# A change to a kernel

A Trainium2 kernel in Tile. Each change is traced through the code before it is run; then its result is given, and at the end why.

## The inputs

From the reference program:

~~~python
kernel_name = 'mk_recurrent_d1_jaxref_r4_2a51d3'
~~~

The reference program's inputs, by name, type and shape:

~~~text
L0_attn_x: float32 [8, 512, 512]
L0_attn_Wq: float32 [512, 256]
L0_attn_Wk: float32 [512, 256]
L0_attn_Wkg1: float32 [512, 16]
L0_attn_Wkg2: float32 [16, 256]
L0_attn_bkg2: float32 [256]
L0_attn_Wv: float32 [512, 512]
L0_attn_Wg: float32 [512, 512]
L0_attn_bg: float32 [512]
L0_attn_Wo: float32 [512, 512]
L0_attn_ln1_w: float32 [512]
L0_attn_ln2_w: float32 [512]
L0_attn_W1: float32 [512, 1408]
L0_attn_W3: float32 [512, 1408]
L0_attn_W2: float32 [1408, 512]
L0_ffn_U: float32 [8, 512, 64]
L0_ffn_V: float32 [8, 64, 512]
L0_ffn_W1: float32 [512, 512]
L0_ffn_b1: float32 [512]
L0_ffn_W2: float32 [512, 8]
L0_ffn_b2: float32 [8]
~~~

## The kernel

This version passes the check below. Parts that the changes do not touch are left out, as marked.

~~~python
import math
from contextlib import ExitStack
import numpy as np
import concourse.bass as bass
import concourse.tile as tile
from concourse import mybir
from concourse.bass import ds
from concourse._compat import with_exitstack
F32 = mybir.dt.float32
F32R = mybir.dt.float32r
BF16 = mybir.dt.bfloat16
I32 = mybir.dt.int32
# ... lines 13 to 15 left out
PSUM = bass.MemoryType.PSUM
DRAM = bass.MemoryType.DRAM
P = 128
NB = 8
L = 512
D = 512
NCH = NB * L // P
NBLK = NCH // 2
KC = D // P
DQ = 256
NH = 16
HD = 32
NR = 16
NE = 8
FF = 1408
NF = FF // P
# ... lines 32 to 43 left out
):
# ... lines 45 to 64 left out
    const = ctx.enter_context(tc.tile_pool(name="const", bufs=1))
# ... lines 66 to 69 left out
    mask, ln2 = cb[:, :P], cb[:, P + DQ :]
# ... lines 71 to 78 left out
    flag = const.tile([1, 1], F32, name="flag")
    flag_i = const.tile([1, 1], I32, name="flag_i")
    def run(sch):
        sch.sort(key=lambda e: e[0])
        with tc.manual_schedule():
            for _, fn in sch:
                fn()
    w2ctx = ExitStack()
    w2p = w2ctx.enter_context(tc.tile_pool(name="w2p", bufs=1, side="right", reuse_waits="tile"))
# ... lines 88 to 91 left out
    def load_w2(sch, t, step, pl):
# ... lines 93 to 97 left out
        def dma():
            r["raw"] = pl.tile([P, D], F32, tag="raw", name="raw", bufs=4)
            sync.dma_start(out=r["raw"], in_=src[k * P : (k + 1) * P, :])
        def scale():
            if sc is not None:
                dve.tensor_scalar(r["raw"], r["raw"], sc[:, k : k + 1], None, ALU.mult)
# ... lines 104 to 113 left out
            dve.tensor_tensor(lo, r["raw"], hi.bitcast(F32), ALU.subtract)
        sch.append((t, dma))
        for d, fn in ((13.8, scale), (19.2, mean), (19.5, center), (21.2, lambda: act.copy(hi, r["raw"])), (23.3, split)):
# ... lines 117 to 119 left out
    a2 = p1.enter_context(tc.tile_pool(name="a2", bufs=2))
    psT = p1.enter_context(tc.tile_pool(name="psT", bufs=2, space=PSUM))
    psM = p1.enter_context(tc.tile_pool(name="psM", bufs=4, space=PSUM))
    psS = p1.enter_context(tc.tile_pool(name="psS", bufs=2, space=PSUM))
    T1 = 25.45
    def bank(pl, name):
        return pl.tile([P, 512], F32, tag="b", name=name)
# ... lines 127 to 138 left out
    def weight_ops(sch):
        raws = {}
        def dma(src, w, k, tag):
            def go():
                if tag == "rr":
                    if k % 2 == 0:
                        raws["rr"] = a2.tile([P, 2, 512], F32, tag=tag, name="raw", bufs=1)
                    r = raws["rr"][:, k % 2]
                else:
                    r = a2.tile([P, 512], F32, tag=tag, name="raw", bufs=4 if tag == "raw" else 2)
# ... lines 149 to 153 left out
        def lo(w, k):
            return lambda: dve.tensor_tensor(w[1][:, k], raws[id(w), k], w[0][:, k].bitcast(F32), ALU.subtract)
        def lo_f1(w, k):
            e = pool if k > 1 else dve
            return lambda: e.tensor_tensor(w[1][:, k], raws[id(w), k], w[0][:, k].bitcast(F32), ALU.subtract)
# ... lines 159 to 164 left out
        def qk_lo(w, k):
            def go():
                for q, sc in ((0, ln1), (1, ln1k)):
                    c = slice(q * DQ, (q + 1) * DQ)
                    dve.scalar_tensor_tensor(w[1][:, k, c], raws[id(w), k][:, c], sc[:, k : k + 1],
                                             w[0][:, k, c].bitcast(F32), ALU.mult, ALU.subtract)
            return go
        for src, w, tags, td, th, tl, fh, fl in (
            (F1, F1w, ("raw",) * 4, -29.0, (-14.2, -14.1, -13.0, -12.8), (-13.0, -12.4, -12.9, -12.75), hi, lo_f1),
            (Wqk, QKw, ("va", "va", "rr", "rr"), -28.4, (0.5, 1.9, 3.3, 3.6), (1.1, 2.5, 3.65, 3.8), qk_hi, qk_lo),
            (VT, Vw, ("vh", "vh", "vl", "vl"), -20.0, (5.0, 7.0, 7.1, 7.2), (7.145, 7.146, 7.18, 7.2), hi, lo),
            (Ur, Uw, ("raw",) * 4, -6.0, (T1 + 4.0, T1 + 5.2, T1 + 6.6, T1 + 7.4), (T1 + 4.6, T1 + 5.8, T1 + 7.2, T1 + 8.0), hi, lo),
        ):
            for k in range(KC):
                sch.append((td + 0.1 * k, dma(src, w, k, tags[k])))
                sch.append((th[k], fh(w, k)))
                sch.append((tl[k], fl(w, k)))
# ... lines 182 to 185 left out
        def g1l():
            dve.tensor_tensor(g1st[:, :, :, 1, :], b3(g1raw), g1st[:, :, :, 0, :].bitcast(F32), ALU.subtract)
        def f2s():
            act.copy(f2st[:, :, 0, :], f2raw)
            dve.tensor_tensor(f2st[:, :, 1, :], f2raw, f2st[:, :, 0, :].bitcast(F32), ALU.subtract)
            act.copy(g2st, g2raw[:96])
            dve.tensor_tensor(g2st[64:96], g2raw[64:96], g2st[64:96].bitcast(F32), ALU.subtract)
        sch.append((-29.4, lambda: sync.dma_start(out=ca, in_=pk_a)))
        sch.append((-28.5, lambda: sync.dma_start(out=cc, in_=pk_c)))
        sch.append((-18.0, lambda: sync.dma_start(out=cb, in_=pk_b)))
        sch.append((-7.0, lambda: dve.tensor_scalar(ln1k, ln1, KSCALE, None, ALU.mult)))
        sch.append((-0.9, lambda: act.copy(ones2, ones[:2, :96])))
        sch.append((-14.5, g1s))
        sch.append((-13.1, g1l))
        sch.append((-1.0, f2s))
    def ffn_block(sch, b, B):
# ... lines 202 to 204 left out
        def at(o, fn, o_end=None, o_beg=None, o_b1=None):
            if end and o_end is not None:
                o = o_end
            if b == 0 and o_beg is not None:
                o = o_beg
            if b == 1 and o_b1 is not None:
                o = o_b1 - T1
            sch.append((base + o, fn))
        r2b = r2_all[:, 2 * b : 2 * b + 2]
        def x_load():
            c["x"] = []
            for j in range(2):
# ... lines 217 to 219 left out
                c["x"].append(xt)
        def x_stats(js):
# ... lines 222 to 230 left out
            dve.tensor_scalar(c["ve"][:, s], c["mv"][:, s, 1], EPS, None, ALU.add)
# ... lines 232 to 234 left out
        def x_norm(js):
            for j in js:
                dve.tensor_scalar(c["x"][j], c["x"][j], c["mv"][:, j, 0:1], c["rs"][:, j : j + 1],
                                  ALU.subtract, ALU.mult)
        def x_ve():
# ... lines 240 to 242 left out
            dve.tensor_scalar(t, t, EPS, None, ALU.add)
# ... lines 244 to 248 left out
        def r2_lo():
            dve.tensor_tensor(c["r2s"][:, :, 1], r2b, c["r2s"][:, :, 0].bitcast(F32), ALU.subtract)
# ... lines 251 to 282 left out
        def trans(key, src, j):
            def go():
                pt = c[key, j] = bank(psT, "p" + key)
                s = c[src][j]
                for k in range(KC):
                    nc.tensor.transpose(pt[:, k * P : (k + 1) * P], s[:, k * P : (k + 1) * P], ident)
            return go
# ... lines 290 to 296 left out
        def x_lo(j):
            def go():
                s = slice(j * P, (j + 1) * P)
                dve.tensor_tensor(c["xl"][:, :, s], c["xT", j].rearrange("p (k t) -> p k t", k=KC),
                                  c["xh"][:, :, s].bitcast(F32), ALU.subtract)
            return go
        for j in range(2):
            at(-T1 + 15.95 + 0.44 * j, trans("xT", "x", j), None, -13.25 + 0.1 * j, 11.3 + 0.01 * j)
# ... lines 305 to 319 left out
        def z1l():
            dve.tensor_tensor(c["zs"][32:64], c["zf"][32:64], c["zs"][32:64].bitcast(F32), ALU.subtract)
# ... lines 322 to 325 left out
        for e in range(KC):
            def h_mm(e=e):
# ... lines 328 to 330 left out
                if e % 2 == 0:
                    c["ph"] = bank(psM, "ph")
# ... lines 333 to 336 left out
            def h_relu(e=e):
                c["hr", e] = a2.tile([P, 2 * P], F32, tag="hr", name="hr")
                act.activation(c["hr", e], c["ph", e], AF.Relu, bias=b1c[:, e : e + 1], scale=1.0)
            def h_hi(e=e):
                act.copy(c["hh"][:, e], c["hr", e])
            def h_lo(e=e):
                dve.tensor_tensor(c["hl"][:, e], c["hr", e], c["hh"][:, e].bitcast(F32), ALU.subtract)
# ... lines 344 to 352 left out
        def z_min():
            c["z"] = a2.tile([P, 2, 2, P], F32, name="z", bufs=1)
            for y in range(2):
                dve.tensor_scalar(c["z"][:, y].rearrange("p j t -> p (j t)"), c["pz"][:, y * 2 * P : (y + 1) * 2 * P],
                                  bkc[:, y : y + 1], 0.0, ALU.add, ALU.min)
        def z_abs():
            c["zt"] = a2.tile([P, 4, P], F32, tag="zt", name="zt", bufs=1)
            for y in range(2):
                act.activation(c["zt"][:, 2 * y : 2 * y + 2].rearrange("p j t -> p (j t)"),
                               c["pz"][:, y * 2 * P : (y + 1) * 2 * P], AF.Abs, bias=bkc[:, y : y + 1], scale=1.0)
        def z_exp():
            act.activation(c["zt"], c["zt"], AF.Exp, scale=-1.0)
        def z_g():
            z = c["z"] = c["z"].rearrange("p y j t -> p (y j) t")
            dve.tensor_tensor(z, z, c["zt"], ALU.subtract)
        def z_tot():
            z = c["z"]
            t = a2.tile([P, 4], F32, name="ztot", bufs=1)
            dve.tensor_reduce(t, z, AX.X, ALU.add)
            dve.scalar_tensor_tensor(z[:, :, 0], t, -0.5, z[:, :, 0], ALU.mult, ALU.add)
        def z_cum():
            c["cu"] = a2.tile([P, 4, P], F32, tag="zt", name="cu", bufs=1)
            for m in range(4):
                dve.tensor_tensor_scan(c["cu"][:, m], ones, c["z"][:, m], 0.0, ALU.mult, ALU.add)
# ... lines 377 to 384 left out
        def lg_mm():
            pl = c["pl"] = bank(psS, "pl")
            for k in range(KC):
                w = f2st[:, k].rearrange("p a e -> p (a e)")
                mm(pl[:16, : 2 * P], w, c["hh"][:, k], start=(k == 0), stop=False)
                mm(pl[:16, : 2 * P], w, c["hl"][:, k], start=False, stop=(k == KC - 1))
        def lg_copy():
            c["lg"] = a2.tile([16, 2 * P], F32, name="lg", bufs=1)
            act.copy(c["lg"], c["pl"][:16, : 2 * P])
# ... lines 394 to 400 left out
        def lg_max():
            l2 = c["l2"]
            al = c["al"] = a2.tile([P, 2, NE], F32, name="al")
            dve.tensor_tensor(al, l2[:, :, 0, :], l2[:, :, 1, :], ALU.add)
            dve.tensor_tensor(al, al, b2c[:, None, :].to_broadcast([P, 2, NE]), ALU.add)
            m = c["m"] = a2.tile([P, 2], F32, name="smx")
            dve.tensor_reduce(m, al, AX.X, ALU.max)
            dve.tensor_tensor(al, al, m[:, :, None].to_broadcast([P, 2, NE]), ALU.subtract)
        def lg_sum():
            al, m = c["al"], c["m"]
            dve.tensor_reduce(m, al, AX.X, ALU.add)
# ... lines 412 to 420 left out
        def qk_mm(a):
            ps = c["pqk", a] = bank(psM, "pqk")
# ... lines 423 to 427 left out
        def e_exp():
            for nm, sc in (("ep", 1.0 / 16.0), ("em", -1.0 / 16.0)):
                c[nm] = a2.tile([P, 2, 2, P], F32, name=nm, bufs=1)
                act.activation(c[nm].rearrange("p y j t -> p (y j) t"), c["cu"], AF.Exp, scale=sc)
# ... lines 432 to 442 left out
        def sp_1():
            c["rr"] = a2.tile([P, 2, 512], F32, tag="rr", name="rr", bufs=1)
            dve.tensor_tensor(c["rr"], qkv(), c["sp"][:, :, 0], ALU.subtract)
            dve.tensor_copy(c["sp"][:, :, 1], c["rr"])
        def sp_2():
            pool.tensor_tensor(c["sp"][:, :, 2], c["rr"], c["sp"][:, :, 1], ALU.subtract)
# ... lines 449 to 479 left out
        for j in range(2):
            def vx_mm(j=j):
                ps = c["pvx", j] = bank(psM, "pvx")
# ... lines 483 to 494 left out
            def v_lo(j=j):
                c["vl", j] = a2.tile([P, KC, P], F32R, tag="vl", name="vl")
                dve.tensor_tensor(c["vl", j], c["vT", j].rearrange("p (k t) -> p k t", k=KC),
                                  c["vh", j].bitcast(F32), ALU.subtract)
            def f_mm(j=j):
                ps = c["pf", j] = bank(psM, "pf")
# ... lines 501 to 511 left out
            at(T1 + 6.1 + 0.44 * j, trans("vT", "va", j), 21.2 + 0.01 * j)
# ... lines 513 to 518 left out
    sch, B = [], {}
# ... lines 520 to 524 left out
    def steepness():
# ... lines 526 to 529 left out
        dve.tensor_reduce(flag, pt[:1, :P], AX.X, ALU.min)
        dve.tensor_scalar(flag, flag, DECAY_MIN, None, ALU.is_lt)
        dve.tensor_tensor(ee_all, e_all[:, : NCH - 1], e_all[:, 1:], ALU.mult)
    sch.append(((NBLK - 1) * T1 + 27.0, steepness))
    def warm_up():
        z = a2.tile([P, 2 * P], F32, tag="hr", name="warm")
        dve.memset(z, 0.0)
        zb = z.bitcast(BF16)
        ps = bank(psM, "warm")
        for _ in range(12):
            mm(ps, zb[:, :P], zb, start=True, stop=True)
    sch.append((-30.0, warm_up))
    run(sch)
    p1.close()
    p3x = ExitStack()
    p3a = p3x.enter_context(tc.tile_pool(name="p3a", bufs=1, reuse_waits="tile"))
    p2 = ExitStack()
# ... lines 547 to 554 stand in the diff
    T2 = 12.8
    X = NCH * T2
    def gla_chunk(sch, i, C):
        c = C[i] = {}
        first = i % 4 == 0
        last = i % 4 == 3
        r2 = r2_all[:, i : i + 1]
        r2sq = r2sq_all[:, i : i + 1]
        base = i * T2
        v3 = lambda t: t.rearrange("p (h e) -> p h e", e=HD)
        def at(o, fn, o_end=None, o_pre=None):
            if i == NCH - 1 and o_end is not None:
                o = o_end
            if i == NCH - 2 and o_pre is not None:
                o = o_pre
            sch.append((base + o, fn))
        def load_x():
            c["xn"] = a2.tile([P, D], F32, tag="xn", name="xn", bufs=4)
            sync.dma_start(out=c["xn"], in_=xn_d[i])
        def load_s():
            c["ks"] = a2.tile([96, NE, 2, P], BF16, tag="ks", name="ks", bufs=2)
            c["qs"] = a2.tile([96, NE, 2, P], BF16, tag="qs", name="qs", bufs=2)
            v = sp_d[i // 2][i % 2].rearrange("s a (c h) y t -> s a c (h y t)", c=NR)
            for dst, a, slots in ((c["ks"], 1, KSLOT), (c["qs"], 0, QSLOT)):
                n = 0
                for s0, step, cnt in slots:
                    src = v[s0 : s0 + cnt, a] if step else v[s0 : s0 + 1, a].to_broadcast([cnt, NR, 2 * NE * P])
                    sync.dma_start(out=dst[n * NR : (n + cnt) * NR].rearrange("p h y t -> p (h y t)"), in_=src)
                    n += cnt
        def load_k():
            if not last:
                c["kt"] = a2.tile([P, DQ], F32, tag="kt", name="kt", bufs=2)
                sync.dma_start(out=c["kt"], in_=kt_d[i // 2][i % 2])
            if not first:
                c["qc"] = a2.tile([P, 2, P], F32, tag="qc", name="qc", bufs=2)
                sync.dma_start(out=c["qc"], in_=qc_d[i // 2][i % 2])
        at(-T2 + (-5.0 if i == 1 else 3.0), load_x)
        at(-T2 + 4.5, load_s)
        at(-T2 + 6.5, load_k)
        def trans(src):
            def go():
                c["pt"] = psT.tile([P, 512], F32, tag="b", name="pt")
                for k in range(KC):
                    nc.tensor.transpose(c["pt"][:, k * P : (k + 1) * P], c[src][:, k * P : (k + 1) * P], ident)
            return go
        def thi(key, bufs):
            def go():
                c[key + "h"] = a2.tile([P, KC, P], F32R, tag=key + "h", name=key + "h", bufs=bufs)
                act.copy(c[key + "h"], c["pt"].rearrange("p (k t) -> p k t", k=KC))
            return go
        def tlo(key, bufs):
            def go():
                c[key + "l"] = a2.tile([P, KC, P], F32R, tag=key + "l", name=key + "l", bufs=bufs)
                dve.tensor_tensor(c[key + "l"], c["pt"].rearrange("p (k t) -> p k t", k=KC),
                                  c[key + "h"].bitcast(F32), ALU.subtract)
            return go
        def proj(key, x, w):
            def go():
                ps = c[key] = psM.tile([P, 512], F32, tag="b", name=key)
# ... lines 614 to 616 left out
        at((6.3, 2.65, 4.85, 6.52, 6.55, 9.1)[min(i, 5)] - T2, trans("xn"))
        at((6.9, 3.22, 4.9, 6.53, 8.1, 9.6)[min(i, 5)] - T2, thi("x", 2))
        at((7.5, 3.23, 5.95, 6.9, 8.56, 10.6)[min(i, 5)] - T2, tlo("x", 2))
        at(0.0, proj("pv", "x", w2t["v"]))
        def v_a():
            c["v"] = a2.tile([P, D], F32, tag="v", name="v")
            act.activation(c["v"], c["pv"], AF.Copy, scale=r2sq)
        def v_b():
            c["vs"] = a2.tile([P, 3, D], BF16, tag="vs", name="vs", bufs=2)
            act.activation(c["vs"][:, 0], c["pv"], AF.Copy, scale=r2sq)
        def v_c():
            c["rv"] = a2.tile([P, D], F32, tag="rv", name="rv")
            dve.tensor_tensor(c["rv"], c["v"], c["vs"][:, 0], ALU.subtract)
# ... lines 630 to 633 left out
        at((4.0, 10.0, 8.1, 8.1, 10.15)[min(i, 4)], lambda: pool.tensor_tensor(c["vs"][:, 2], c["rv"], c["vs"][:, 1], ALU.subtract), 10.0)
        for y in range(2):
            def sc(y=y):
                ps = c["psc", y] = psC.tile([P, NE, P], F32, tag="b", name="psc")
# ... lines 638 to 643 left out
                c["at", y] = a2.tile([P, 3, NE, P], BF16, tag="at", name="at", bufs=3)
                act.copy(c["at", y][:, 0], c["am", y])
            def rr(y=y):
                (pool if i > 1 or (i, y) == (1, 0) else dve).tensor_tensor(c["am", y], c["am", y], c["at", y][:, 0], ALU.subtract)
            def a1(y=y):
                act.copy(c["at", y][:, 1], c["am", y])
            def a3(y=y):
                dve.tensor_tensor(c["at", y][:, 2], c["am", y], c["at", y][:, 1], ALU.subtract)
# ... lines 652 to 658 left out
        def g_a():
            c["gt"] = a2.tile([P, D], F32, tag="gt", name="gt", bufs=2)
            dve.scalar_tensor_tensor(c["gt"], c["pg"], r2, bgc, ALU.mult, ALU.add)
        at((8.53, 11.0, 6.95, 8.53)[min(i, 3)], g_a)
        at(11.9 if i else T2 + 7.15, lambda: act.activation(c["gt"], c["gt"], AF.Silu))
        if not last:
            def kvm():
                c["pk"] = psK.tile([P, 2, DQ], F32, tag="b", name="pk")
# ... lines 667 to 671 left out
            def kvs():
                if not first:
                    dve.tensor_tensor(c["kv"], c["kv"], C[i - 1]["Sn"], ALU.add)
            def kvn():
                c["Sn"] = a2.tile([P, 2, DQ], F32, tag="S", name="S", bufs=2)
                for y in range(2):
                    act.activation(c["Sn"][:, y], c["kv"][:, y], AF.Copy, scale=ee_all[:, i, y : y + 1])
            at(9.55, kvm)
            at(T2 + 0.9, kve)
            at(T2 + 1.5, kvs)
            at(T2 + (2.1, 6.06, 5.6, 2.1)[min(i, 3)], kvn)
        def inter():
            if not first:
                for y in range(2):
                    mm(c["po"][:, y, :, 0], c["qc"][:, y], C[i - 1]["Sn"][:, y].rearrange("p (h e) -> p h e", e=HD),
                       start=False, stop=True, skip_group_check=True)
        def av(y):
            def go():
                if y == 0:
                    c["po"] = psO.tile([P, 2, NE, 2, HD], F32, tag="b", name="po")
                a, vs = c["at", y], c["vs"]
                for hh in range(NE):
                    h = y * NE + hh
                    cs = slice(h * HD, (h + 1) * HD)
                    o = c["po"][:, y, hh]
# ... lines 697 to 699 left out
                for hh in range(NE):
                    cs = slice((y * NE + hh) * HD, (y * NE + hh + 1) * HD)
                    mm(c["po"][:, y, hh, 0], a[:, 0, hh], vs[:, 2, cs], start=False, stop=first and hh == NE - 1,
                       skip_group_check=True)
            return go
        at(T2 + 3.5, av(0), T2 + 1.0)
        at(T2 + 4.4, av(1), T2 + 1.9)
        at(T2 + 5.65, inter, T2 + 2.8)
        def n_o1():
            c["o1"] = a2.tile([P, 2, NE, HD], F32, tag="o1", name="o1")
            act.activation(c["o1"], c["po"][:, :, :, 1], AF.Copy, scale=r2)
        def n_oc():
            c["oc"] = a2.tile([P, D], F32, tag="oc", name="oc")
            dve.scalar_tensor_tensor(c["oc"].rearrange("p (y h e) -> p y h e", y=2, h=NE), c["po"][:, :, :, 0], r2, c["o1"],
                                     ALU.mult, ALU.add)
        def n_sq():
            c["sq"] = a2.tile([P, D], F32, tag="o1", name="sq")
            act.activation(c["sq"], c["oc"], AF.Square)
        def n_yg():
            c["yg"] = a2.tile([P, D], F32, tag="yg", name="yg")
            dve.tensor_tensor(c["yg"], c["oc"], c["gt"], ALU.mult)
        def n_vr():
            c["vr"] = a2.tile([P, NH], F32, tag="vr", name="vr", bufs=2)
            dve.tensor_reduce(c["vr"], v3(c["sq"]), AX.X, ALU.add)
            dve.tensor_scalar(c["vr"], c["vr"], 1.0 / HD, EPS, ALU.mult, ALU.add)
        def n_rs():
            c["rs"] = a2.tile([P, NH], F32, tag="rs", name="rs", bufs=2)
            pool.tensor_tensor(c["rs"], c["vr"], neghalf, ALU.pow)
        def n_y():
            c["y"] = c["yg"]
            pool.tensor_tensor(v3(c["y"]), v3(c["yg"]), c["rs"][:, :, None].to_broadcast([P, NH, HD]), ALU.mult)
        at(T2 + (6.55 if i else 4.45), n_o1, T2 + 3.7)
        at(T2 + (7.1 if i else 4.6), n_oc, T2 + 4.2)
        at(T2 + (8.0 if i else 5.915), n_sq, T2 + 4.8)
        at(T2 + (7.7 if i else 10.905), n_yg, T2 + 4.8)
# ... lines 735 to 743 stand in the diff
                c["x2"] = p3a.tile([P, D], F32, tag="mx", name="x2", bufs=2)
            else:
                c["x2"] = a2.tile([P, D], F32, tag="x2", name="x2")
            dve.tensor_tensor(c["x2"], c["pw"], c["xn"], ALU.add)
        def x2_store():
# ... lines 749 to 759 stand in the diff
    NSB = 4
    TA, TW = 9.1, 5.22
    TB = NF * (TA + TW)
    base3 = X + 17.5
    d2p = {}
    SLOT = {"A11": 2, "A12": 3, "A22": 1, "S1": 4, "S2": 5, "S3": 6, "S4": 7}
    HOME = {"A11": "wvh", "S2": "wvl", "A12": "wgh", "S3": "wgl", "A22": "woh", "S4": "wol"}
    ORDER = ("A11", "S2", "A12", "S3", "S1", "A22", "S4")
    BM = {"B22": 0, "B11": 1, "B21": 2, "T1": 3, "T2": 4, "T3": 5, "T4": 6}
    rows128 = lambda d, i: d[i * P : (i + 1) * P, :]
    S, Bm = [{} for _ in range(NSB)], {}
    def x_prep(sch, s, times, dS):
        c = S[s]
        c["R"] = {}
        def x_load(t):
            def go():
                c["mx", t] = p3a.tile([P, D], F32, tag="mx", name="mx", bufs=2)
                sync.dma_start(out=c["mx", t], in_=x2_d[8 * s + t])
            return go
        def x_sq(t):
            def go():
                c["ms", t] = p3a.tile([P, 1], F32, tag="ms", name="ms", bufs=2)
                if t % 4 not in c["R"]:
                    c["R"][t % 4] = p3a.tile([P, 8, 2, P], F32, tag="R", name="R", bufs=4)
                sq = c["R"][t % 4][:, 4:6].rearrange("p a b t -> p (a b t)")
                act.activation(sq, c["mx", t], AF.Square, accum_out=c["ms", t])
            return go
        def x_ms(t):
            return lambda: dve.tensor_scalar(c["ms", t], c["ms", t], 1.0 / D, EPS, ALU.mult, ALU.add)
        def x_r(t):
            return lambda: pool.tensor_tensor(c["ms", t], c["ms", t], neghalf[:, :1], ALU.pow)
        def x_n(t):
            return lambda: dve.tensor_scalar(c["mx", t], c["mx", t], c["ms", t], None, ALU.mult)
        def x_T(t):
            def go():
                pt = c["mpt", t] = (d2p["T"].tile([P, 512], F32, tag="T", name="mpt") if s else psT.tile([P, 512], F32, tag="b", name="mpt"))
                for k in range(KC):
                    nc.tensor.transpose(pt[:, k * P : (k + 1) * P], c["mx", t][:, k * P : (k + 1) * P], ident)
            return go
        def x_R(t):
            def go():
                r = c["R"][t % 4][:, 2:4] if t < 4 else c["R"][t % 4][:, 0:2]
                r = r.rearrange("p a b t -> p (a b) t")
                for k in range(KC):
                    act.activation(r[:, k], c["mpt", t][:, k * P : (k + 1) * P], AF.Copy, scale=ln2[:, k : k + 1])
            return go
        def x_S(p, n):
            def go():
                r = c["R"][p]
                o, a, b, op = ((4, 0, 1, ALU.add), (6, 2, 0, ALU.subtract), (5, 4, 2, ALU.subtract), (7, 3, 5, ALU.subtract))[n]
                dve.tensor_tensor(r[:, o], r[:, a], r[:, b], op)
            return go
        for n, t in enumerate((0, 4, 1, 5, 2, 6, 3, 7)):
            for u, fn in zip(times(n), (x_load(t), x_sq(t), x_ms(t), x_r(t), x_n(t), x_T(t), x_R(t))):
                sch.append((u, fn))
            if t > 3:
                for i, d in enumerate(dS):
                    sch.append((u + d, x_S(t - 4, i)))
    def a_conv(sch, s, m, p, th, tl, eng):
        c = S[s]
        r = lambda: c["R"][p][:, SLOT[m]]
        cs = slice(p * P, (p + 1) * P)
        def hi():
            if m not in c:
                pl, tag = (w2p, HOME[m]) if m in HOME else (p3a, "S1")
                c[m] = pl.tile([P, 2, 2, 512], F32R, tag=tag, name=m)
            act.copy(c[m][:, 0, :, cs], r())
        def lo():
            eng.tensor_tensor(c[m][:, 1, :, cs], r(), c[m][:, 0, :, cs].bitcast(F32), ALU.subtract)
        sch.append((th, hi))
        sch.append((tl, lo))
    def b_ops(sch, g, times):
# ... lines 832 to 845 stand in the diff
            dve.tensor_tensor(t[:, 2], w[:, 1], w[:, 0], ALU.subtract)
            dve.tensor_tensor(t[:, 1], w[:, 1], t[:, 0], ALU.subtract)
            dve.tensor_tensor(t[:, 3], w[:, 3], t[:, 1], ALU.subtract)
        def part(n):
            return (c["raw"][:, 1:], slice(0, 3)) if n == 0 else (c["t"], slice(3, 7))
        def hi(n):
            def go():
                if n == 0:
                    pl = d2p["d2"] if g % 2 else p3a
                    for j in "hl":
                        c[j] = pl.tile([P, 7, 2 * P], F32R, tag=f"b{j}{g % 2}", name=f"b{j}")
                src, s = part(n)
                act.copy(c["h"][:, s], src)
            return go
        def lo(n):
            def go():
                src, s = part(n)
                pool.tensor_tensor(c["l"][:, s], src, c["h"][:, s].bitcast(F32), ALU.subtract)
            return go
# ... lines 865 to 871 stand in the diff
                if a == "A11":
                    e["X"] = psK.tile([P, 512], F32, tag="b", name="X")
# ... lines 874 to 880 stand in the diff
                    ah, al = c[a][:, 0, k], c[a][:, 1, k]
                    mm(o, bh, ah, start=start and k == 0, stop=False, skip_group_check=True)
                    mm(o, bh, al, start=False, stop=False, skip_group_check=True)
# ... lines 884 to 890 stand in the diff
        def p1c():
            act.copy(tmp("P1"), e["X"])
        def u2():
            dve.tensor_tensor(tmp("U2"), e["P1"], e["Y"], ALU.add)
        def sa1():
            if f == 0:
                c["u"] = d2p["d2"].tile([P, NF, 2, 512], F32, tag="u", name="u")
            act.activation(u(0), e["X"], AF.Silu)
        def u3():
            dve.tensor_tensor(tmp("U3"), e["P1"], e["Y"], ALU.add)
        def c22():
            dve.tensor_tensor(e["U3"], e["U3"], e["Z"], ALU.add)
        def c21():
            dve.tensor_tensor(e["P1"], e["P1"], e["Y"], ALU.add)
        def sa2():
            act.activation(u(1), e["P1"], AF.Silu)
        def c12():
# ... lines 908 to 950 stand in the diff
            return go
        for o, fn in ((-TW, w_dma), (-3.6, w_hi), (-3.0, w_lo), (-TW + 0.1, u_hi(0)), (-TW + 0.2, u_lo(0)), (-2.5, u_hi(1)),
                      (-2.4, u_lo(1)), (0.0, wo(0)), (2.6, wo(1))):
            sch.append((t0 + o, fn))
    def f_ops(sch, s, t, tl, tw):
        c = S[s]
        i = 8 * s + t
        end = s == NSB - 1
        e = {}
        def f_load():
            if t % 2 == 0:
                c["fr"] = p3a.tile([P, 4, 512], F32, tag="R", name="fr", bufs=4)
            k = 2 * (t % 2)
            e["xg"], e["fg"] = c["fr"][:, k], c["fr"][:, k + 1]
            e["fx"] = p3a.tile([P, D], F32, tag="mx", name="fx", bufs=2)
            sync.dma_start(out=e["xg"], in_=x2_d[i])
            sync.dma_start(out=e["fg"], in_=f_d[i])
            sync.dma_start(out=e["fx"], in_=rows128(x_f, i))
        def f_silu():
            act.activation(e["fg"], e["fg"], AF.Silu)
        def f_mul():
            pool.tensor_tensor(e["xg"], e["xg"], e["fg"], ALU.mult)
            pool.tensor_tensor(e["xg"], e["xg"], e["fx"], ALU.add)
        def f_o():
            dve.tensor_tensor(e["fg"], c["po", t], e["fg"], ALU.mult)
        def f_s():
            (dve if end and t > 5 else pool).tensor_tensor(e["xg"], e["xg"], e["fg"], ALU.add)
        def f_st():
            sync.dma_start(out=rows128(out_f, i), in_=e["xg"])
        for u, fn in ((tl, f_load), (tl + 3.3, f_silu), (tl + 3.9, f_mul), (tw - 5.2 + 0.65 * (t + 1), f_o),
                      (tw - 4.6 + 0.65 * (t + 1), f_s), (tw - 3.0 + (1.25 if not end else 0.65) * (t + 1), f_st)):
# ... lines 982 to 1015 stand in the diff
    steep = nc.values_load(flag_i[0:1, 0:1], min_val=0, max_val=1)
    with tc.If(steep > 0):
        with ExitStack() as ps:
            exact_path(ps, tc, x, Wqk, Wkg1, Wkg2, bkg2, Wv, Wg, bg, Wo, W123, c_ind,
                       f_all, ident, ln1, ln1k, ln2, bd, neghalf, out)
def exact_path(ctx, tc, x, Wqk, Wkg1, Wkg2, bkg2, Wv, Wg, bg, Wo, W123, c_ind,
               f_all, ident, ln1, ln1k, ln2, bd, neghalf, out):
    nc = tc.nc
    sync, act, dve, pool, mm = nc.sync, nc.scalar, nc.vector, nc.gpsimd, nc.tensor.matmul
    wp = ctx.enter_context(tc.tile_pool(name="xw", bufs=1))
    sb = ctx.enter_context(tc.tile_pool(name="xs", bufs=1))
    tp = ctx.enter_context(tc.tile_pool(name="xt", bufs=2))
    psA = ctx.enter_context(tc.tile_pool(name="xpa", bufs=4, space=PSUM))
    psO = ctx.enter_context(tc.tile_pool(name="xpo", bufs=1, space=PSUM))
    def bank():
        return psA.tile([P, 512], F32, tag="b", name="xb")
    def load(src, n, scale, name):
        w = wp.tile([P, KC, n], F32, name=name)
        sync.dma_start(out=w, in_=src.rearrange("(k p) n -> p k n", p=P))
        if scale is not None:
            for k in range(KC):
                dve.tensor_scalar(w[:, k], w[:, k], scale[:, k : k + 1], None, ALU.mult)
# ... lines 1038 to 1053 left out
    w13 = wp.tile([P, 2, NF, KC, P], F32, name="xw13")
    w2 = wp.tile([P, NF, D], F32, name="xw2")
    for f in range(NF):
# ... lines 1057 to 1060 left out
    for k in range(KC):
        dve.tensor_scalar(w13[:, :, :, k], w13[:, :, :, k], ln2[:, k : k + 1], None, ALU.mult)
# ... lines 1063 to 1078 left out
    with tc.For_i(0, NB, 1) as b:
# ... lines 1080 to 1084 left out
        for t in range(4):
# ... lines 1086 to 1093 left out
            dve.tensor_scalar(r[:, 0:1], mv[:, 1:2], EPS, None, ALU.add)
# ... lines 1095 to 1097 left out
            dve.tensor_scalar(r[:, 1:2], r[:, 1:2], EPS, None, ALU.add)
            rsqrt(r[:, 1:2], 1)
            dve.tensor_scalar(xt, xt, mv[:, 0:1], r[:, 0:1], ALU.subtract, ALU.mult)
# ... lines 1101 to 1111 left out
        po = [psO.tile([P, 512], F32, tag=f"o{t}", name=f"xo{t}") for t in range(4)]
        for y in range(2):
# ... lines 1114 to 1120 left out
            dve.tensor_scalar(z, pz, bkc[:, y : y + 1], None, ALU.add)
            act.activation(aT, z, AF.Abs)
            act.activation(aT, aT, AF.Exp, scale=-1.0)
            act.activation(aT, aT, AF.Ln, bias=1.0)
            dve.scalar_tensor_tensor(aT, z, 0.0, aT, ALU.min, ALU.subtract)
            act.activation(aT, aT, AF.Exp, scale=1.0 / 16.0)
            for eh in range(2):
# ... lines 1128 to 1133 left out
                for el in range(NR):
# ... lines 1135 to 1140 left out
                    dve.tensor_tensor_scan(sc, aT, kv, 0.0, ALU.mult, ALU.add)
                    dve.tensor_tensor(sc, sc, qT, ALU.mult)
                    for t in range(4):
                        o = po[t].rearrange("p (y h e) -> p y h e", y=2, h=NE)[:, y, :, e]
# ... lines 1145 to 1147 left out
        for t in range(4):
# ... lines 1149 to 1152 left out
            dve.tensor_tensor(gt, pg, bgc, ALU.add)
            act.activation(gt, gt, AF.Silu)
            pv = po[t].rearrange("p (h e) -> p h e", e=HD)
            mu = tp.tile([P, NH], F32, name="xmu")
            dve.tensor_reduce(mu, pv, AX.X, ALU.add)
            dve.tensor_scalar(mu, mu, 1.0 / HD, None, ALU.mult)
            oc = tp.tile([P, NH, HD], F32, tag="kv", name="xoc")
            dve.tensor_tensor(oc, pv, mu[:, :, None].to_broadcast([P, NH, HD]), ALU.subtract)
            sq = tp.tile([P, NH, HD], F32, tag="sc", name="xsq")
            dve.tensor_tensor(sq, oc, oc, ALU.mult)
            dve.tensor_reduce(mu, sq, AX.X, ALU.add)
            dve.tensor_scalar(mu, mu, 1.0 / HD, EPS, ALU.mult, ALU.add)
# ... lines 1165 to 1173 left out
            dve.tensor_tensor(xs[:, t], pw, xs[:, t], ALU.add)
# ... lines 1175 to 1177 left out
            dve.tensor_scalar(ms, ms, 1.0 / D, EPS, ALU.mult, ALU.add)
# ... lines 1179 to 1182 left out
        for f in range(NF):
# ... lines 1184 to 1190 left out
            for t in range(4):
                mm(pm[t], u[:, t * P : (t + 1) * P], w2[:, f], start=(f == 0), stop=(f == NF - 1))
        for t in range(4):
# ... lines 1194 to 1200 left out
            dve.tensor_tensor(s, pm[t], s, ALU.add)
            dve.tensor_tensor(s, s, ft, ALU.mult)
            dve.tensor_tensor(s, s, xt, ALU.add)
            sync.dma_start(out=ob[rows, :], in_=s)
_CHP = np.arange(DQ).reshape(2, NE, NR).transpose(0, 2, 1).reshape(-1)
def _prepare(inputs):
# ... lines 1207 to 1218 left out
    w123 = [A(n).reshape(KC, P, NF, P).transpose(2, 1, 0, 3).reshape(NF, P, KC * P) for n in ("W3", "W1")]
    return {
# ... lines 1221 to 1229 left out
        "W123": np.concatenate(w123 + [A("W2").reshape(NF, P, D)], axis=2),
        "Ur": Fn("U").transpose(0, 2, 1).reshape(D, D),
        "VT": Fn("V").reshape(D, D).T,
# ... lines 1233 to 1235 left out
        "pk_c": np.concatenate([ones, np.tile(g2, (P // NR, 1)), bk.reshape(2, P).T, rows(Fn("b1")), rep(Fn("b2")),
# ... lines 1237 to 1239 left out
def kernel(**inputs):
# ... lines 1241 to 1245 left out
    for name, a in _prepare(inputs).items():
        a = np.ascontiguousarray(a)
        arrays[f"in_{name}_dram"] = a
        args.append(nc.dram_tensor(f"in_{name}_dram", a.shape, mybir.dt.from_np(a.dtype), kind="ExternalInput").ap())
    args.append(nc.dram_tensor("out_0_dram", (NB, L, D), F32, kind="ExternalOutput").ap())
# ... lines 1251 to 1254 left out
~~~

## The check

Each version is built for the chip and then run in the instruction-level simulator with its race detector on. The run must end, and the outputs must be finite and agree with the reference within bounds. A version can fail by a data race, a semaphore race, a deadlock, NaN or inf, wrong values, a read of memory that it has not written, or a refusal by the build. The simulator fills memory that was never written with NaN and refuses most reads of bytes that still belong to an earlier tile. Tile gives a tile its slot at its first write; tiles of one tag take their slots in the order in which the code first writes them, while other ready work may be reordered; a deadlock over slots is found when the kernel is built. The race detector takes semaphore waits and drains, with what follows from them, as order. Queue order serves between TensorE's matmuls and transposes, except in the row-tile case below; on another engine it does not order a compute instruction's write after an earlier compute instruction's read, whatever the distance. It also counts as data races, when nothing orders them, two engines on one PSUM bank and 32-partition quadrant, reads included; two matmuls from different row tiles of one tiling mode into one bank and quadrant; and two Pool instructions in which different Q7 cores both read or both write the same 16 partitions, the cores being counted from each operand's start partition. A wait on an engine's compute instruction covers its earlier compute instructions. Most reads of SBUF or PSUM bytes last written under another tensor's name are refused, padding included.

## Change 1, to the kernel above

~~~diff
--- before.py
+++ after.py
@@ -547,8 +547,8 @@
     a2 = p2.enter_context(tc.tile_pool(name="b2", bufs=1, reuse_waits="tile"))
     psK = p3x.enter_context(tc.tile_pool(name="qsK", bufs=1, space=PSUM, reuse_waits="tile"))
     psM = p3x.enter_context(tc.tile_pool(name="qsM", bufs=2, space=PSUM, reuse_waits="tile"))
+    psC = p3x.enter_context(tc.tile_pool(name="qsC", bufs=1, space=PSUM, reuse_waits="tile"))
     psT = p2.enter_context(tc.tile_pool(name="qsT", bufs=1, space=PSUM, reuse_waits="tile"))
-    psC = p2.enter_context(tc.tile_pool(name="qsC", bufs=1, space=PSUM, reuse_waits="tile"))
     psO = p2.enter_context(tc.tile_pool(name="qsO", bufs=1, space=PSUM, reuse_waits="tile"))
     bdv = bd.rearrange("p h e -> p (h e)")[:, None, :].to_broadcast([P, 2, DQ])
     maskb = mask[:, None, :].to_broadcast([P, NE, P])
@@ -735,9 +735,9 @@
         at(T2 + (8.55 if i else 5.955), n_vr, T2 + 5.4)
         at(T2 + (10.05 if i else 10.05), n_rs, T2 + 6.1)
         at(T2 + (10.1 if i else 10.91), n_y, T2 + 9.1)
-        at(2 * T2 + (6.0, 5.7, 5.7, 2.6)[min(i, 3)], trans("y"), T2 + 11.8, 2 * T2 + 3.6)
-        at(2 * T2 + (6.05, 6.0, 6.0, 3.8)[min(i, 3)], thi("y", 1), T2 + 12.3, 2 * T2 + 4.3)
-        at(2 * T2 + (6.1, 6.3, 6.3, 5.3)[min(i, 3)], tlo("y", 1), T2 + 12.8, 2 * T2 + 4.75)
+        at(2 * T2 + (6.0, 5.7, 5.7, 2.6)[min(i, 3)], trans("y"), T2 + 11.8, 2 * T2 + 4.7)
+        at(2 * T2 + (6.05, 6.0, 6.0, 3.8)[min(i, 3)], thi("y", 1), T2 + 12.3, 2 * T2 + 4.5)
+        at(2 * T2 + (6.1, 6.3, 6.3, 5.3)[min(i, 3)], tlo("y", 1), T2 + 12.8, 2 * T2 + 5.0)
         at(2 * T2 + 10.4, proj("pw", "y", w2t["o"]), T2 + 14.8, 2 * T2 + 6.6)
         def x2():
             if i >= NCH - 2:
@@ -749,11 +749,10 @@
             sync.dma_start(out=x2_d[i], in_=c["x2"])
         at(2 * T2 + 13.05, x2, T2 + 17.4, 2 * T2 + 9.3)
         if i >= NCH - 2:
-            sch3.append((X + 12.0, x2_store))
+            sch.append((X + (17.47 if i == NCH - 1 else 12.0), x2_store))
         else:
             at(2 * T2 + 14.5, x2_store)
     bgc = a2.tile([P, D], F32, name="bgc")
-    sch3 = []
     sch, C = [(-2.0 * T2, lambda: sync.dma_start(out=bgc, in_=bg.partition_broadcast(P)))], {}
     for i in range(NCH):
         gla_chunk(sch, i, C)
@@ -832,14 +831,16 @@
         f = g % NF
         c = Bm[g] = {}
         def dma():
-            if g:
+            if g > 1:
                 c["raw"] = d2p["d2"].tile([P, 4, 2 * P], F32, tag="br", name="br", bufs=2)
+            elif g == 1:
+                c["t"], c["raw"] = (S[0]["R"][p][:, 2:6].rearrange("p a b t -> p a (b t)") for p in (2, 3))
             else:
                 c["all"] = p3a.tile([P, 8, 2 * P], F32, tag="R", name="br0", bufs=4)
                 c["raw"], c["t"] = c["all"][:, :4], c["all"][:, 4:]
             sync.dma_start(out=c["raw"].rearrange("p a m -> p (a m)"), in_=W123[f, :, :1024])
         def adds():
-            if g:
+            if g > 1:
                 c["t"] = d2p["d2"].tile([P, 4, 2 * P], F32, tag="bt", name="bt")
             w, t = c["raw"], c["t"]
             dve.tensor_tensor(t[:, 0], w[:, 0], w[:, 2], ALU.subtract)
@@ -865,7 +866,8 @@
         for u, fn in zip(times, (dma, adds, hi(0), hi(1), lo(0), lo(1))):
             sch.append((u, fn))
     def ab_ops(sch, s, f, t0):
-        c, b = S[s], Bm[s * NF + f]
+        g = s * NF + f
+        c, b = S[s], Bm[g]
         e = {}
         def prod(dst, a, m, start):
             def go():
@@ -874,7 +876,7 @@
                 if a == "S2":
                     e["Y"] = psM.tile([P, 512], F32, tag="b", name="Y")
                 if a == "S1":
-                    e["Z"] = d2p["T"].tile([P, 512], F32, tag="Z", name="Z")
+                    e["Z"] = d2p["T"].tile([P, 512], F32, tag="Z", name="Z") if g else psC.tile([P, 2, 512], F32, tag="b", name="Z")[:, 0]
                 o, i = e[dst], BM[m]
                 for k in range(2):
                     bh, bl = (b[j][:, i, k * P : (k + 1) * P] for j in "hl")
@@ -884,7 +886,11 @@
                     mm(o, bl, ah, start=False, stop=k == 1, skip_group_check=True)
             return go
         def tmp(n):
-            e[n] = d2p["d2"].tile([P, 512], F32, tag=n, name=n)
+            if g:
+                e[n] = d2p["d2"].tile([P, 512], F32, tag=n, name=n)
+            else:
+                p, o = {"P1": (0, 2), "U2": (0, 4), "U3": (1, 2)}[n]
+                e[n] = c["R"][p][:, o : o + 2].rearrange("p a b t -> p (a b t)")
             return e[n]
         def u(h):
             return c["u"][:, f, h]
@@ -908,43 +914,52 @@
             dve.tensor_tensor(e["U2"], e["U2"], e["Z"], ALU.add)
         def gate(h):
             return lambda: dve.tensor_tensor(u(h), u(h), e["U3" if h else "U2"], ALU.mult)
-        for o, fn in (
-            (0.0, prod("X", "A11", "B11", True)), (1.3, prod("Y", "S2", "T2", True)), (2.6, prod("X", "A12", "B21", False)),
-            (3.9, prod("Y", "S3", "T3", False)), (5.2, prod("Z", "S1", "T1", True)), (6.5, prod("Y", "A22", "T4", False)),
-            (7.8, prod("Z", "S4", "B22", False)),
-            (1.35, p1c), (2.65, u2), (3.95, sa1), (5.25, u3), (6.55, c22), (7.85, c21), (8.6, sa2),
-            (9.15, c12), (9.2, gate(1)), (9.25, gate(0)),
-        ):
+        ops = (prod("X", "A11", "B11", True), prod("Y", "S2", "T2", True), prod("X", "A12", "B21", False),
+               prod("Y", "S3", "T3", False), prod("Z", "S1", "T1", True), prod("Y", "A22", "T4", False),
+               prod("Z", "S4", "B22", False), p1c, u2, sa1, u3, c22, c21, sa2, c12, gate(1), gate(0))
+        times = (0.0, 1.3, 2.6, 3.9, 5.2, 6.5, 7.8, 1.35, 2.65, 3.95, 5.25, 6.55, 7.85, 8.6, 9.15, 9.2, 9.25)
+        if g == 0:
+            o = X - t0
+            times = [o + x for x in (3.1, 5.5, 8.0, 9.0, 12.5, 17.6, 17.64, 3.3, 8.1, 17.456, 9.1, 17.67, 17.66, 17.68, 17.69, 19.1, 19.15)]
+        elif g == 1:
+            o = X - t0
+            times = [o + x for x in (17.65, 17.7, 17.9, 18.2, 18.3, 18.4, 18.5, 17.66, 18.0, 18.1, 18.25, 18.6, 18.75, 18.8, 18.85, 18.9, 18.95)]
+        for o, fn in zip(times, ops):
             sch.append((t0 + o, fn))
     def wo_ops(sch, s, f, t0):
         c = S[s]
         e = {}
-        d2 = d2p["d2"]
         def w_dma():
-            e["w"] = d2.tile([P, 512], F32, tag="w2r", name="w2r")
+            e["w"] = d2p["d2"].tile([P, 512], F32, tag="w2r", name="w2r")
             sync.dma_start(out=e["w"], in_=W123[f, :, 1024:])
         def w_hi():
-            e["wh"] = d2.tile([P, 512], F32R, tag="w2h", name="w2h", bufs=2)
+            e["wh"] = d2p["d2"].tile([P, 512], F32R, tag="w2h", name="w2h", bufs=2)
             act.copy(e["wh"], e["w"])
         def w_lo():
-            e["wl"] = d2.tile([P, 512], F32R, tag="w2l", name="w2l", bufs=2)
+            e["wl"] = d2p["d2"].tile([P, 512], F32R, tag="w2l", name="w2l", bufs=2)
             dve.tensor_tensor(e["wl"], e["w"], e["wh"].bitcast(F32), ALU.subtract)
         def u_hi(h):
             def go():
-                e["uh", h] = d2.tile([P, 512], F32R, tag="uh", name="uh", bufs=3)
+                e["uh", h] = d2p["d2"].tile([P, 512], F32R, tag="uh", name="uh", bufs=3)
                 act.copy(e["uh", h], c["u"][:, f, h])
             return go
         def u_lo(h):
             def go():
-                e["ul", h] = d2.tile([P, 512], F32R, tag="ul", name="ul", bufs=3)
+                e["ul", h] = d2p["d2"].tile([P, 512], F32R, tag="ul", name="ul", bufs=3)
                 dve.tensor_tensor(e["ul", h], c["u"][:, f, h], e["uh", h].bitcast(F32), ALU.subtract)
             return go
         def wo(h):
             def go():
                 if f == 0:
                     for t in range(4 * h, 4 * h + 4):
-                        pl, tag = ((psK, "b"), (psM, "b"), (psM, "b"), "o0", "Z", "T", "o1", "o2")[t] if t < 3 else (d2p["T"], (0, 0, 0, "o0", "Z", "T", "o1", "o2")[t])
-                        c["po", t] = pl.tile([P, 512], F32, tag=tag, name=f"mo{t}")
+                        if t == 2:
+                            pair = psC.tile([P, 2, 512], F32, tag="b", name="mo23")
+                        if t in (2, 3):
+                            c["po", t] = pair[:, t - 2]
+                        else:
+                            pl, tag = {0: (psK, "b"), 1: (psM, "b"), 4: (psM, "b"), 5: (d2p["T"], "o"),
+                                       6: (d2p["T"], "Z"), 7: (d2p["T"], "T")}[t]
+                            c["po", t] = pl.tile([P, 512], F32, tag=tag, name=f"mo{t}")
                 for t in range(4):
                     s_ = slice(t * P, (t + 1) * P)
                     mm3(c["po", 4 * h + t], e["uh", h][:, s_], e["ul", h][:, s_], e["wh"], e["wl"], f == 0, f == NF - 1)
@@ -982,34 +997,35 @@
             sch.append((u, fn))
     x_prep(sch, 0, lambda n: [(13.0 + n) * T2 + o for o in (-6.0, 1.0, 1.1, 3.0, 5.35, T2 - 0.05, T2 + 0.3)], (0.9, 0.9, 0.9, 0.9))
     b_ops(sch, 0, [11.0 * T2 + o for o in (0.0, 8.0, 9.0, 9.3, 9.8, T2)])
-    run(sch)
-    p2.close()
     p3 = ExitStack()
-    d2p["d2"] = p3.enter_context(tc.tile_pool(name="d2", bufs=1, reuse_waits="tile"))
-    d2p["T"] = p3.enter_context(tc.tile_pool(name="rsT", bufs=1, space=PSUM, reuse_waits="tile"))
-    for n, m in enumerate(ORDER):
+    def turn():
+        p2.close()
+        d2p["d2"] = p3.enter_context(tc.tile_pool(name="d2", bufs=1, reuse_waits="tile"))
+        d2p["T"] = p3.enter_context(tc.tile_pool(name="rsT", bufs=1, space=PSUM, reuse_waits="tile"))
+    sch.append((X + 17.45, turn))
+    for m, th, tl in zip(ORDER, (0.0, 0.9, 4.6, 4.9, 5.5, 17.46, 17.55), (0.3, 1.5, 6.0, 6.1, 6.2, 17.5, 17.59)):
         for p in range(4):
-            a_conv(sch3, 0, m, p, base3 + 1.3 * n - 5.0 + 0.1 * p, base3 + 1.3 * n - 4.5 + 0.1 * p, dve)
+            a_conv(sch, 0, m, p, X + th + 0.01 * p, X + tl + 0.01 * p, dve)
     for s in range(NSB):
         Bs = base3 + s * TB
         Ws = Bs + NF * TA
         for f in range(NF):
             t0 = Bs + TA * f
-            ab_ops(sch3, s, f, t0)
+            ab_ops(sch, s, f, t0)
             g = s * NF + f + 1
             if g < NSB * NF:
-                b_ops(sch3, g, [t0 + o for o in (-8.6, 3.4, 2.0, 4.8, 2.8, 5.8)])
+                b_ops(sch, g, [t0 + o for o in (-8.6, 3.4, 2.0, 4.8, 2.8, 5.8)] if g > 1 else [X + o for o in (11.0, 14.0, 17.455, 17.47, 17.46, 17.475)])
         for f in range(NF):
-            wo_ops(sch3, s, f, Ws + TW * f)
+            wo_ops(sch, s, f, Ws + TW * f)
         for t in range(8):
-            f_ops(sch3, s, t, Ws + 18.0 + 3.6 * t, Ws + NF * TW)
+            f_ops(sch, s, t, Ws + 18.0 + 3.6 * t, Ws + NF * TW)
         if s < NSB - 1:
-            x_prep(sch3, s + 1, lambda n: [Bs + TA * (n + 1) + o for o in (0.0, 4.0, 7.9, 8.0, TA + 1.9, TA + 3.85, TA + 4.85)],
+            x_prep(sch, s + 1, lambda n: [Bs + TA * (n + 1) + o for o in (0.0, 4.0, 7.9, 8.0, TA + 1.9, TA + 3.85, TA + 4.85)],
                    (1.1, 2.4, 3.7, TA - 2.95))
             for k in range(28):
-                a_conv(sch3, s + 1, ORDER[k % 7], k // 7, Ws + 0.3 + 0.6 * k, Ws + 0.7 + 0.6 * k, pool if k % 2 else dve)
-    sch3.append((base3 + NSB * TB - 20.0, lambda: dve.tensor_copy(flag_i, flag)))
-    run(sch3)
+                a_conv(sch, s + 1, ORDER[k % 7], k // 7, Ws + 0.3 + 0.6 * k, Ws + 0.7 + 0.6 * k, pool if k % 2 else dve)
+    sch.append((base3 + NSB * TB - 20.0, lambda: dve.tensor_copy(flag_i, flag)))
+    run(sch)
     p3.close()
     p3x.close()
     w2ctx.close()
~~~

### Trace

1. The hunks in order.
 - psC moves from p2 to p3x, still bufs=1.
 - For i = NCH-2, the o_pre times of trans("y"), thi("y") and tlo("y") change from 3.6/4.3/4.75 to 4.7/4.5/5.0 past 2*T2.
 - x2_store and all sch3 entries go into sch, so there is one run.
 - b_ops: g == 1 borrows R[2] and R[3], slots 2:6.
 - ab_ops: for g == 0, Z comes from psC and P1/U2/U3 sit in R[0] and R[1]; new time lists for g 0 and 1.
 - wo_ops: d2 is looked up late, and the po tiles are placed anew.
 - p2.close() and the opening of d2 and rsT become an entry, turn, at X+17.45.
 - a_conv gets new times for s = 0.

2. PSUM banks. psC's tile is [P,8,128] F32 = 4096 bytes, so 2 banks. Before turn: psK 1, psM 2, psC 2, psT 1, psO [P,2,8,2,32] F32 = 4096 bytes, so 2. The sum is 8. After turn: psK 1, psM 2, psC 2, and rsT with tags Z, T, o = 3. The sum is 8 again. The pair [P,2,512] puts mo2 and mo3 on one bank each. This closes.

3. Turn. Are chunk 31's uses of p2 tiles traced before X+17.45? Base of chunk 31 is X-T2, so proj pw is at X+14.8 and x2 at X+17.4. x2_store at X+17.47 reads c["x2"], which for i >= NCH-2 comes from p3a. The first d2 use in the printed lines is u in sa1 of g 0 at X+17.456, after turn. In wo_ops the d2p lookups happen inside the closures. This closes.

4. The y transposes of chunk 30. NCH = 8*512/128 = 32, so NCH-2 = 30 and base = X-2*T2. In `at`, `if i == NCH - 2 and o_pre is not None: o = o_pre`. The keys become trans X+4.7, thi X+4.5, tlo X+5.0. `run` does `sch.sort(key=lambda e: e[0])` and calls the functions in that order under manual_schedule. thi("y") is therefore traced before trans("y"). For chunk 31 the order stays 11.8, 12.3, 12.8, and for the others 2.6, 3.8, 5.3.

5. What does thi then read? `act.copy(c[key + "h"], c["pt"]...)` reads c["pt"], which trans sets. At X+4.5 the last setter for chunk 30 is trans("xn"), at base + 9.1 - T2 = X-3*T2+9.1. No KeyError arises, since that entry exists. The copy thus becomes one more accessor of the old xn transpose tile.

6. Does that tile still hold its slot? psT has tag "b" and bufs=1. The next psT tiles that the printed keys show are chunk 28's y at X-4*T2+2*T2+2.6 = X-2*T2+2.6, chunk 31's xn at X-2*T2+9.1, and chunk 29's y at X-T2+2.6. x_prep's mpt tiles for s = 0 use the same tag as well. Each needs the one slot. A tile's release depends on all its accessors, and chunk 30's xn tile now has an accessor at X+4.5.

7. Follow the waits. PE's transposes for chunk 28's y need the slot, so they wait for chunk 30's thi("y") on ScalarE. On ScalarE, chunk 28's thi("y") at X-2*T2+3.8 stands ahead of that copy, and it reads what those transposes write. The PSUM page of the Trainium skill gives ScalarE's queue as strict FIFO, so the X+4.5 copy cannot pass it. The cycle is: PE transpose waits for slot, slot waits for the late ACT copy, ACT copy waits behind an ACT copy that needs the PE transpose. A slot cycle of this kind is found at build. With the former times 3.6 before 4.3, thi read its own new tile and no such edge existed.

8. Could the late copy be moved ahead by the scheduler? The schedule is manual and tiles of one tag are first written in code order. The copy also needs its yh slot (bufs=1), whose earlier holder is chunk 29's yh; that holder is filled only after chunk 29's y transposes at X-T2+2.6, which follow chunk 28's in the psT slot. Even a freely reordered copy would wait for those, so the cycle remains.

9. Temporaries of g 0. P1 is R[0] slots 2:4, written by p1c at X+3.3. Is slot 3 free? SLOT gives A12 = 3, and a_conv for A12 with p = 0 reads `c["R"][p][:, SLOT[m]]` at X+4.6 and X+6.0. P1 overwrites R[0]'s slot 3 first, so A12's columns for p = 0 are converted from P1. U2 in slots 4:6 at X+8.1 comes after S1's lo at X+6.2, and U3 in R[1] slots 2:4 at X+9.1 comes after A12's lo at about X+6.0. Only P1 is wrong, and it would give wrong values.

10. Order of the sums. Formerly c22 (6.55) added Z after S1 (5.2) but before S4 (7.8), while c12 (9.15) took the full Z. Now for g 0 S4 is at 17.64 and c22 at 17.67; for g 1 S4 is at 18.5 and c22 at 18.6. c22 then adds S4's product too, another wrong value for f = 0 and f = 1. u2 (8.1, before S3 at 9.0) and u3 (9.1, before A22 at 17.6) keep their partial sums in g 0.

11. g 1's raw and t lie in R[2] and R[3], slots 2:6, from the DMA at X+11.0. Slots 2 to 5 were last read for s = 0 by S1's lo at about X+6.2; A22 (slot 1) and S4 (slot 7), converted at X+17.46 and later, are untouched. This closes.

12. Ranking. Steps 9 and 10 predict wrong numbers, but only in a kernel that gets built and runs. The inverted pair of step 4 ties up psT's single slot on any schedule and comes first. The forecast is a deadlock over that slot at build, with wrong values as the fallback.

Verdict before the run: it deadlocks (chance of passing: 4 in 100).

### Result

The version deadlocked.

~~~text
DeadlockException: Deadlock detected!
Tile pt_11904 (needed by I-11905, InstMatmult from kernel.py::598) is waiting for a slot of tag 'b' of pool 'qsT' (bufs=1); all of that tag's slots are held by pt_11849.
Tile qc_12035 (needed by I-12036, InstDMACopy from kernel.py::590) is waiting for a slot of tag 'qc' (without tag= or offset=, a tile's tag is its name) of pool 'b2' (bufs=2); all of that tag's slots are held by qc_11626, qc_11817.
If the tiles on a line above must be live at the same time, raise bufs= for their tag or give some of them another tag.
  line 1267, in kernel: with _tile.TileContext(nc) as tc:
~~~

## Trying a fix

Steps 4 and 7 found it: pt_11904 waits for qsT's one slot, held by pt_11849, because thi at 4.5 precedes trans at 4.7; the qc line likely follows. A repair keys trans earlier. Steps 9 and 10 hold: P1 must follow A12's conversion, and c22 must precede S4.

~~~diff
--- before.py
+++ after.py
@@ -736,5 +736,5 @@
         at(T2 + (10.05 if i else 10.05), n_rs, T2 + 6.1)
         at(T2 + (10.1 if i else 10.91), n_y, T2 + 9.1)
-        at(2 * T2 + (6.0, 5.7, 5.7, 2.6)[min(i, 3)], trans("y"), T2 + 11.8, 2 * T2 + 4.7)
+        at(2 * T2 + (6.0, 5.7, 5.7, 2.6)[min(i, 3)], trans("y"), T2 + 11.8, 2 * T2 + 4.4)
         at(2 * T2 + (6.05, 6.0, 6.0, 3.8)[min(i, 3)], thi("y", 1), T2 + 12.3, 2 * T2 + 4.5)
         at(2 * T2 + (6.1, 6.3, 6.3, 5.3)[min(i, 3)], tlo("y", 1), T2 + 12.8, 2 * T2 + 5.0)
@@ -921,8 +921,8 @@
         if g == 0:
             o = X - t0
-            times = [o + x for x in (3.1, 5.5, 8.0, 9.0, 12.5, 17.6, 17.64, 3.3, 8.1, 17.456, 9.1, 17.67, 17.66, 17.68, 17.69, 19.1, 19.15)]
+            times = [o + x for x in (3.1, 5.5, 8.0, 9.0, 12.5, 17.6, 17.64, 6.3, 8.1, 17.456, 9.1, 17.62, 17.66, 17.68, 17.69, 19.1, 19.15)]
         elif g == 1:
             o = X - t0
-            times = [o + x for x in (17.65, 17.7, 17.9, 18.2, 18.3, 18.4, 18.5, 17.66, 18.0, 18.1, 18.25, 18.6, 18.75, 18.8, 18.85, 18.9, 18.95)]
+            times = [o + x for x in (17.65, 17.7, 17.9, 18.2, 18.3, 18.4, 18.5, 17.66, 18.0, 18.1, 18.25, 18.45, 18.75, 18.8, 18.85, 18.9, 18.95)]
         for o, fn in zip(times, ops):
             sch.append((t0 + o, fn))
~~~

Keys 4.4, 4.5 and 5.0 make thi read its own tile, so pt_11849 is released early. P1 at 6.3 follows A12's last read near 6.03 and precedes the A12 product at 8.0. Both c22 entries now see only S1's product in Z. Bank counts stay at 8. What remains is a fault in the left-out lines, or an SBUF or slot conflict across turn that the deadlock hid; the printed orders show none. Chance of passing: 83 in 100.

The patched version passed the check.

The pass confirms that the slot deadlock is gone and that the three edits together give accepted values; it was not run on a chip. Putting `trans("y")` before `thi("y")` cures the fault, at the price of 0.3 of that retiming; `p1c` also moves from 3.3 to 6.3, and `c22` from 17.67 to 17.62 for g 0 and from 18.6 to 18.45 for g 1. The P1 and c22 moves follow from the printed times, but no run tested them alone, and the first fault hid both.

## Why change 1 failed

The deciding rule is Tile's own: a slot is freed only after all accessors of its tile, so a read through a stale `c["pt"]` prolongs the old tile's life. The message shows only that the slot is still held. Before the change, 3.6 sorted before 4.3, so the copy read the tile that its own transposes had just written. The repair restores that order with 4.4 before 4.5.

On a chip. The build stops while the instructions are being ordered, so no program exists and nothing reaches a chip.

The trace in hindsight. The forecast of a deadlock was right; steps 4 to 7 decided it, and step 8 showed that reordering could not help. Step 3 is false in "The first d2 use in the printed lines is u in sa1 of g 0 at X+17.456": `hi(0)` of g 1 takes a d2 tile at X+17.455, still after turn at 17.45. Step 4 is false in "for the others 2.6, 3.8, 5.3": chunk 0 has 6.0, 6.05, 6.1, and chunks 1 and 2 have 5.7, 6.0, 6.3; the order still holds. The second faults of steps 9 and 10 follow from the printed times. The patched version mends both and passes, but no run had them without the deadlock, so their effect on the check was not seen.

To carry over. When schedule keys are retimed under a sorted manual schedule, check for every index, special cases included, that the function setting a shared dictionary entry still sorts before the one reading it. A read through a stale entry keeps the old tile's slot held, and where that read itself has to wait for a later user of the slot, the build deadlocks.
